# A change to a kernel

A Trainium2 kernel in Tile. Each change is traced through the code before it is run; then its result is given, and at the end why.

## The inputs

From the reference program:

~~~python
kernel_name = 'mk_macaron_d2_jaxref_r8_8c9dd1'
~~~

The reference program's inputs, by name, type and shape:

~~~text
L0_attn_x: float32 [4, 512, 128]
L0_attn_W_qkv: float32 [128, 3072]
L0_attn_RF: float32 [16, 64, 64]
L0_attn_W_out: float32 [1024, 128]
L0_attn_b_out: float32 [128]
L0_ffn_w_gate: float32 [16, 128]
L0_ffn_w1_e: float32 [16, 64, 128]
L0_ffn_w3_e: float32 [16, 64, 128]
L0_ffn_w2_e: float32 [16, 128, 64]
L0_ffn_w1_s: float32 [128, 128]
L0_ffn_w3_s: float32 [128, 128]
L0_ffn_w2_s: float32 [128, 128]
L1_attn_w_qkv: float32 [128, 3072]
L1_attn_w_o: float32 [1024, 128]
L1_attn_log_p: float32 [16, 1, 1]
L1_attn_log_a: float32 [16, 1, 1]
L1_attn_w1: float32 [32, 32]
L1_attn_b1: float32 [32]
L1_attn_w2: float32 [32, 16]
L1_attn_b2: float32 [16]
L1_ffn_Wg: float32 [128, 512]
L1_ffn_bg: float32 [512]
L1_ffn_Wu: float32 [128, 512]
L1_ffn_bu: float32 [512]
L1_ffn_Wd: float32 [512, 128]
L1_ffn_bd: float32 [128]
L1_ffn_Wq: float32 [128, 512]
L1_ffn_keys: float32 [4, 64, 2, 64]
L1_ffn_down_embed: float32 [512, 128]
L1_ffn_up_embed: float32 [512, 128]
~~~

## The kernel

This version passes the check below. Parts that the changes do not touch are left out, as marked.

~~~python
from contextlib import ExitStack
import numpy as np
import concourse.bass as bass
import concourse.tile as tile
from concourse import mybir
from concourse._compat import with_exitstack
from concourse.masks import make_identity
FP = mybir.dt.float32
AF = mybir.ActivationFunctionType
ALU = mybir.AluOpType
AX = mybir.AxisListType
PSUM = bass.MemoryType.PSUM
DRAM = bass.MemoryType.DRAM
P = 128
NB, SEQ, DIM = 4, 512, 128
NT = NB * SEQ // P
BT = SEQ // P
H, DH = 16, 64
NHP = H // 2
EPS_LN = 1e-5
NE, FE = 16, 64
NG = 4
NCH = NE * FE // P
PH, NK, TK, NX = 4, 64, 8, 512
NXC = NX // P
NEAR, NFAR = TK * NK, TK * TK
ALL = NEAR + NFAR
GQ = 8
XTOP = SEQ - GQ
RW = 640
KW = XTOP + P
GW = XTOP + 20
TW = XTOP + 72
ORDERED = {getattr(mybir.EngineType, e) for e in ("PE", "DVE", "Activation", "Pool")}
MASKED = -1.0e30
LOWEST = -3.0e38
TAKEN = -2.9e38
def bc(ap, axis, n):
    shape = list(ap.shape)
    shape.insert(axis, n)
    return ap.unsqueeze(axis).to_broadcast(shape)
def rows(q):
    a = q % 4 * 2 * H + q // 4
    return slice(a, a + 2 * H - 1, 2)
class Route:
    def __init__(u, net, i, sb, ps, tag, spare=False):
        u.net, u.nc, u.i, u.sb, u.ps, u.tag, u.spare = net, net.nc, i, sb, ps, tag, spare
    def best(u):
        nc, sb = u.nc, u.sb
        u.top8 = sb.tile([P, 2, PH, TK], FP, tag="best", name="best")
        for h in range(PH):
            nc.vector.max(u.top8[:, 1, h, :], u.sim[:, 1, h, :])
            nc.vector.max(u.top8[:, 0, h, :], u.sim[:, 0, h, TK:])
    def near(u):
        nc, sb = u.nc, u.sb
        u.al = sb.tile([P, PH, NEAR + 2 * NFAR], FP, tag="al", name="al")
        for h in range(PH):
            nc.gpsimd.tensor_tensor(
                u.al[:, h, :NEAR].rearrange("p (i j) -> p i j", j=NK),
                bc(u.sim[:, 0, h, :TK], 2, NK),
                bc(u.sim[:, 1, h], 1, TK),
                ALU.add,
            )
    def far(u):
        nc = u.nc
        for k, x in enumerate((u.top8[:, 0], u.sim[:, 0, :, :TK])):
            at = NEAR + k * NFAR
            nc.gpsimd.tensor_tensor(
                u.al[:, :, at : at + NFAR].rearrange("p h (i j) -> p h i j", j=TK),
                bc(x, 3, TK),
                bc(u.top8[:, 1], 2, TK),
                ALU.add,
            )
    def tops(u, *heads):
        if not heads[0]:
            u.top = u.sb.tile([P, PH, TK], FP, tag="top", name="top")
        for h in heads:
            u.nc.vector.max(u.top[:, h, :], u.al[:, h, NEAR:])
        if heads[-1] == PH - 1:
            u.least = u.sb.tile([P, PH], FP, tag="least", name="least")
            u.nc.vector.tensor_scalar(u.least, u.top[:, :, 0], -1.0, None, ALU.mult)
    def replace(u, *heads):
        if not heads[0]:
            u.rep = u.sb.tile([P, PH, ALL], FP, tag="rep", name="rep", bufs=1 if u.spare else 2)
        for h in heads:
            u.nc.vector.match_replace(
                u.rep[:, h, :], u.top[:, h, :], u.al[:, h, :ALL], LOWEST
            )
    def take(u, half):
        for h in (2 * half, 2 * half + 1):
            u.tops(h)
            u.replace(h)
    def norm8(u):
        nc, sb = u.nc, u.sb
        ex = sb.tile([P, PH, TK], FP, tag="ex", name="ex")
        u.z = sb.tile([P, PH], FP, tag="z", name="z")
# ... lines 97 to 105 left out
    def shift(u):
        nc = u.nc
        nc.vector.tensor_tensor(u.z, u.least, u.z, ALU.subtract)
    def exps(u):
        nc = u.nc
        if u.spare:
            u.wt = u.al[:, :, :ALL]
        else:
            u.wt = u.sb.tile([P, PH, ALL], FP, tag="wt", name="wt")
        for h in range(PH):
            nc.scalar.activation(
                u.wt[:, h, :], u.al[:, h, :ALL], AF.Exp, bias=u.z[:, h : h + 1]
            )
    def select(u):
        u.nc.vector.scalar_tensor_tensor(u.wt, u.rep, TAKEN, u.wt, ALU.is_lt, ALU.mult)
    def heads(u):
        nc, sb = u.nc, u.sb
        nc.gpsimd.tensor_tensor(u.wt[:, 0:2], u.wt[:, 0:2], u.wt[:, 2:4], ALU.add)
        u.ws = sb.tile([P, ALL + 1], FP, tag="ws", name="ws", bufs=1 if u.spare else 2)
        nc.gpsimd.tensor_tensor(u.ws[:, :ALL], u.wt[:, 0], u.wt[:, 1], ALU.add)
        x = u.net.xs[u.i]
        nc.gpsimd.tensor_tensor(x, x, u.net.bd, ALU.add)
    def last(u):
        nc = u.nc
        ws = u.ws
        nc.vector.tensor_reduce(
            ws[:, ALL : ALL + 1], ws[:, NEAR - 1 : ALL], AX.X, ALU.add
        )
        nc.vector.tensor_copy(ws[:, NEAR - 1 : NEAR], ws[:, ALL : ALL + 1])
    def turn(u):
        nc, ps = u.nc, u.ps
        u.pw = ps.tile([P, NXC, P], FP, tag=u.tag, name="pw")
        for c in range(NXC):
            nc.tensor.transpose(u.pw[:, c, :], u.ws[:, c * P : (c + 1) * P], u.net.ident)
        u.po = ps.tile([P, DIM], FP, tag=u.tag, name="po")
# ... lines 141 to 148 left out
    def weigh(u):
        nc, sb = u.nc, u.sb
        u.cT = sb.tile([P, NXC, P], FP, tag="cT", name="cT", bufs=1 if u.spare else 2)
        nc.vector.tensor_tensor(u.cT, u.pw, u.sP, ALU.mult)
    def finish(u):
        nc = u.nc
        for c in range(NXC):
            nc.tensor.matmul(
                u.po, u.cT[:, c, :], u.net.up[:, c, :], start=False, stop=(c == NXC - 1)
            )
    def add(u):
        u.net.residual(u.i, u.po, 0.5)
class Net:
    def __init__(self, ctx, tc, t):
        self.tc, self.nc, self.t = tc, tc.nc, t
        nc = self.nc
        const = ctx.enter_context(tc.tile_pool(name="const", bufs=1, reuse_waits="tile"))
        self.const = const
        self.xs, self.pinned = [], False
        self.tokens()
        self.ident = const.tile([P, P], FP, tag="ident", name="ident")
        make_identity(nc, self.ident)
        self.nhalf = const.tile([P, BT], FP, tag="nhalf", name="nhalf")
        nc.vector.memset(self.nhalf, -0.5)
    def tokens(self):
        x_tok = self.t["x"].flatten_outer_dims()
        for i in range(NT):
            xi = self.const.tile([P, DIM], FP, tag=f"x{i}", name=f"x{i}")
            eng = self.nc.sync if i % 2 else self.nc.scalar
            eng.dma_start(xi, x_tok[i * P : (i + 1) * P, :])
            self.xs.append(xi)
    def load(self, pool, name, shape, src, eng=None):
        w = pool.tile(shape, FP, tag=name, name=name)
        ins = (eng or self.nc.sync).dma_start(w, src)
        if self.pinned:
            self.tc.keep_in_program_order(ins)
        return w
    def evac(self, k, out, in_):
        if k % 2:
            self.nc.vector.tensor_copy(out, in_)
        else:
            self.nc.scalar.copy(out, in_)
    def norm_T(self, blk, sb, ps, ps_tag, keep=None):
        return self.norm_T_apply(blk, sb, ps, ps_tag, self.norm_T_stats(blk, sb), keep)
    def norm_T_stats(self, blk, sb):
        nc = self.nc
        st = sb.tile([P, BT, 6], FP, tag="ln_st", name="ln_st")
        mv = sb.tile([P, BT, 2], FP, tag="ln_mv", name="ln_mv")
        for i in range(BT):
            nc.vector.bn_stats(st[:, i, :], self.xs[blk * BT + i])
            nc.vector.bn_aggr(mv[:, i, :], st[:, i, :])
        ve = sb.tile([P, BT], FP, tag="ln_ve", name="ln_ve")
        nc.gpsimd.tensor_scalar(ve, mv[:, :, 1], EPS_LN, None, ALU.add)
        rs = sb.tile([P, BT], FP, tag="ln_rs", name="ln_rs")
        nc.gpsimd.tensor_tensor(rs, ve, self.nhalf, ALU.pow)
        return mv, rs
    def norm_T_apply(self, blk, sb, ps, ps_tag, stats, keep=None, bufs=2):
        nc = self.nc
        mv, rs = stats
        pt = ps.tile([P, SEQ], FP, tag=ps_tag, name="ln_pt")
        for i in range(BT):
            if keep is None:
                xn = sb.tile([P, DIM], FP, tag="ln_xn", name="ln_xn")
# ... lines 212 to 217 left out
        xT = sb.tile([P, SEQ], FP, tag="ln_xT", name="ln_xT", bufs=bufs)
        nc.scalar.copy(xT, pt)
        return xT
    def norm_stats(self, i, sb):
        nc = self.nc
        st = sb.tile([P, 6], FP, tag="lt_st", name="lt_st")
        mv = sb.tile([P, 2], FP, tag="lt_mv", name="lt_mv")
        nc.vector.bn_stats(st, self.xs[i])
        nc.vector.bn_aggr(mv, st)
        rs = sb.tile([P, 1], FP, tag="lt_rs", name="lt_rs")
        nc.gpsimd.tensor_scalar(rs, mv[:, 1:2], EPS_LN, None, ALU.add)
        nc.gpsimd.tensor_tensor(rs, rs, self.nhalf[:, 0:1], ALU.pow)
        return mv, rs
    def norm_apply(self, i, sb, stats):
        mv, rs = stats
        xn = sb.tile([P, DIM], FP, tag="lt_xn", name="lt_xn")
        self.nc.vector.tensor_scalar(xn, self.xs[i], mv[:, 0:1], rs, ALU.subtract, ALU.mult)
        return xn
    def norm_turn(self, xn, sb, ps, tag="mm", bufs=2):
        pt = ps.tile([P, P], FP, tag=tag, name="lt_pt")
        self.nc.tensor.transpose(pt, xn, self.ident)
        xT = sb.tile([P, P], FP, tag="lt_xT", name="lt_xT", bufs=bufs)
        self.nc.scalar.copy(xT, pt)
        return xT
    def spread(self, sb, sd, parts):
        nc = self.nc
        d = sd.tile([NE, SEQ], FP, tag="rows", name="rows")
        for a, rows in parts:
            nc.sync.dma_start(d[rows, :], a)
        w = sb.tile([P, NE // 2, SEQ], FP, tag="spread", name="spread")
        for o in range(2):
            at = d[o::2, :]
            at = bass.AP(at.tensor, at.offset, [[0, DH], *at.ap])
            nc.sync.dma_start(w[o * DH : (o + 1) * DH], at)
        return w
    def residual(self, i, psum, scale):
        self.nc.vector.scalar_tensor_tensor(self.xs[i], psum, scale, self.xs[i], ALU.mult, ALU.add)
    def moe_weights(self, pool):
        t = self.t
        self.wg0 = self.load(pool, "wg0", [P, NE], t["w_gateT"])
        self.w1 = self.load(pool, "w1", [P, NE * FE + P], t["w1T"])
        self.w3 = self.load(pool, "w3", [P, NE * FE + P], t["w3T"], self.nc.scalar)
        self.w2 = self.load(
            pool, "w2", [P, NCH + 1, DIM], t["w2T"].rearrange("(c p) h -> p c h", p=P)
        )
        self.tri = self.load(pool, "tri", [P, NE, NE], t["tri"].partition_broadcast(P))
    def moe(self, between=None):
        nc, tc = self.nc, self.tc
        with (
            tc.tile_pool(name="m_sb", bufs=2, reuse_waits="tile") as sb,
            tc.tile_pool(name="m_d", bufs=2, space=DRAM) as sd,
            tc.tile_pool(name="m_ps", bufs=5, space=PSUM, reuse_waits="tile") as ps,
            tc.tile_pool(name="m_ps1", bufs=1, space=PSUM, reuse_waits="tile") as ps1,
            tc.tile_pool(name="m_po", bufs=2, space=PSUM, reuse_waits="tile") as pso,
        ):
            def gate(blk):
                xT = self.norm_T(blk, sb, ps, "mm")
                pl = ps1.tile([P, BT, NE], FP, tag="gate", name="pl")
# ... lines 276 to 279 left out
                s = sb.tile([P, BT, NE], FP, tag="s", name="s")
                nc.scalar.activation(s, pl, AF.Sigmoid)
                s4 = s.rearrange("p t (g k) -> p (t g) k", k=NE // NG)
                hi = sb.tile([P, BT * NG, 2], FP, tag="hi", name="hi")
                lo = sb.tile([P, BT * NG, 2], FP, tag="lo", name="lo")
                nc.vector.tensor_tensor(hi, s4[:, :, 0:4:2], s4[:, :, 1:4:2], ALU.max)
                nc.vector.tensor_tensor(lo, s4[:, :, 0:4:2], s4[:, :, 1:4:2], ALU.min)
                m1 = sb.tile([P, BT * NG], FP, tag="m1", name="m1")
                m2 = sb.tile([P, BT * NG], FP, tag="m2", name="m2")
                m3 = sb.tile([P, BT * NG], FP, tag="m3", name="m3")
# ... lines 290 to 293 left out
                gs = sb.tile([P, BT, NG], FP, tag="gs", name="gs")
                nc.vector.tensor_tensor(gs.rearrange("p t g -> p (t g)"), m1, m2, ALU.add)
                def rank(v, n, tag):
                    gt = sb.tile([P, BT, n, n], FP, tag=f"gt{tag}", name="gt", bufs=1)
                    eq = sb.tile([P, BT, n, n], FP, tag=f"eq{tag}", name="eq", bufs=1)
                    other, own = bc(v, 2, n), bc(v, 3, n)
                    tri = bc(self.tri[:, :n, :n], 1, BT)
                    nc.vector.tensor_tensor(eq, other, own, ALU.is_equal)
                    nc.gpsimd.tensor_tensor(eq, eq, tri, ALU.mult)
                    nc.vector.tensor_tensor(gt, other, own, ALU.is_gt)
                    nc.gpsimd.tensor_tensor(gt, gt, eq, ALU.add)
                    r = sb.tile([P, BT, n], FP, tag=f"rk{tag}", name="rk")
                    nc.vector.tensor_reduce(r, gt, AX.X, ALU.add)
                    return r
                ok = rank(gs, NG, "g")
                nc.vector.tensor_scalar(ok, ok, 1.5, None, ALU.is_lt)
                mk = sb.tile([P, BT, NE], FP, tag="mk", name="mk")
# ... lines 311 to 316 left out
                w = sb.tile([P, BT, NE], FP, tag="wsel", name="w")
# ... lines 318 to 325 left out
                ws = sb.tile([P, BT], FP, tag="ws", name="ws")
# ... lines 327 to 330 left out
                pc = ps1.tile([NE, SEQ], FP, tag="gate", name="pcT")
                for i in range(BT):
                    nc.tensor.transpose(pc[:, i * P : (i + 1) * P], w[:, i, :], self.ident)
                cT = sb.tile([NE, SEQ], FP, tag="cT", name="cT")
                nc.vector.tensor_copy(cT, pc)
                return xT, self.spread(sb, sd, [(cT, slice(0, NE))])
            def experts(blk, xT, cw):
                hT = sb.tile([P, NCH + 1, SEQ], FP, tag="hT", name="hT")
                for c in range(NCH + 1):
                    pg = ps.tile([P, SEQ], FP, tag="mm", name="pg")
                    nc.tensor.matmul(pg, self.w1[:, c * P : (c + 1) * P], xT, start=True, stop=True)
                    pu = ps.tile([P, SEQ], FP, tag="mm", name="pu")
                    nc.tensor.matmul(pu, self.w3[:, c * P : (c + 1) * P], xT, start=True, stop=True)
                    g = sb.tile([P, SEQ], FP, tag="g", name="g", bufs=4)
# ... lines 345 to 350 left out
                for i in range(BT):
                    po = pso.tile([P, DIM], FP, tag="po", name="po")
# ... lines 353 to 367 left out
    def linear_loads(self, pool):
        t = self.t
        self.wqkT = self.load(
            pool, "wqkT", [P, 2 * NHP, DIM], t["W_qkT"].rearrange("(c p) i -> p c i", p=P)
        )
        self.rf = self.load(pool, "rf", [P, NHP, DH], t["RFp"])
        self.wvT = self.load(pool, "wvT", [P, NHP, DIM], t["W_vT"].rearrange("(c p) i -> p c i", p=P))
        self.wout = self.load(
            pool, "wout", [P, NHP, DIM], t["W_out"].rearrange("(c p) o -> p c o", p=P)
        )
    def linear_fold(self, pool):
        nc, tc = self.nc, self.tc
        self.wf = wf = pool.tile([P, 2, H * DH], FP, tag="wf", name="wf")
        self.wvo = wvo = pool.tile([P, NHP, 2, DIM], FP, tag="wvo", name="wvo")
        self.bout = self.load(pool, "bout", [P, DIM], self.t["b_out"].partition_broadcast(P))
        self.tiny = pool.tile([P, 1], FP, tag="tiny", name="tiny")
        nc.vector.memset(self.tiny, 1e-6)
        with tc.tile_pool(name="af_ps", bufs=4, space=PSUM, reuse_waits="tile") as ps:
            for s in range(2):
                for odd in range(2):
                    r = slice(odd * DH, (odd + 1) * DH)
                    pf = ps.tile([P, NHP, DH], FP, tag="pf", name="pf")
# ... lines 390 to 399 left out
                    pw = ps.tile([P, NHP // 2, DIM], FP, tag="pf", name="pw")
# ... lines 401 to 406 left out
    def linear_attn(self):
        nc, tc, wf = self.nc, self.tc, self.wf
        with (
            tc.tile_pool(name="a_w", bufs=1, reuse_waits="tile") as wp,
            tc.tile_pool(name="a_sb", bufs=2, reuse_waits="tile") as sb,
            tc.tile_pool(name="a_d", bufs=2, space=DRAM) as sd,
            tc.tile_pool(name="a_ps", bufs=5, space=PSUM, reuse_waits="tile") as ps,
            tc.tile_pool(name="a_po", bufs=3, space=PSUM, reuse_waits="tile") as pso,
        ):
            kbs = []
            for j in range(2):
                kb = wp.tile([P, NHP, 32], FP, tag=f"kb{j}", name=f"kb{j}")
                nc.gpsimd.memset(kb, 0.0)
                kbs.append(kb)
            def features(b):
                xn = sb.tile([P, BT, DIM + 1], FP, tag="xn", name="xn")
# ... lines 423 to 427 left out
                phk = sb.tile([P, BT, H * DH], FP, tag="phk", name="phk", bufs=1)
                for i in range(BT):
                    for half in range(2):
                        cols = slice(half * SEQ, (half + 1) * SEQ)
                        pk = ps.tile([P, SEQ], FP, tag="mm", name="pk")
# ... lines 433 to 439 left out
                phq = sb.tile([P, NHP, SEQ], FP, tag="phq", name="phq")
                for c in range(NHP):
                    pq = ps.tile([P, SEQ], FP, tag="mm", name="pq")
# ... lines 443 to 447 left out
                U = sb.tile([P, NHP, DIM + 1], FP, tag="U", name="U")
                c0 = 0
                for k, n in enumerate((3, 3, 2)):
                    pu = pso.tile([P, n, DIM + 1], FP, tag="po", name="pu")
# ... lines 452 to 469 left out
                pd = pso.tile([P, SEQ], FP, tag="po", name="pd")
# ... lines 471 to 481 left out
                rd = sb.tile([P, SEQ], FP, tag="rd", name="rd")
# ... lines 483 to 490 left out
            def output(b, phq, U, rn):
                UT = sb.tile([P, NHP, P], FP, tag="UT", name="UT", bufs=1)
                M = sb.tile([P, NHP, DIM], FP, tag="M", name="M")
                for half in range(2):
                    cs = range(half * 4, half * 4 + 4)
                    pt = ps.tile([P, 4, P], FP, tag="mm", name="pt")
# ... lines 497 to 499 left out
                    pm = ps.tile([P, 4, DIM], FP, tag="mm", name="pm")
# ... lines 501 to 515 left out
                for i in range(BT):
                    py = pso.tile([P, DIM], FP, tag="po", name="py")
# ... lines 518 to 530 left out
    def peer_weights(self, pool, soon):
        t, nc = self.t, self.nc
        D = NX
# ... lines 534 to 542 left out
        self.wsim = pool.tile([P, 2 * PH * NK], FP, tag="wsim", name="wsim")
        self.wqT = self.load(soon, "wqT", [P, PH, DIM], t["WqT"].rearrange("(c p) i -> p c i", p=P))
        self.kT = self.load(soon, "keysT", [P, PH, NK], t["keysT"])
    def peer_fold(self):
        nc, tc = self.nc, self.tc
        with tc.tile_pool(name="pf_ps", bufs=1, space=PSUM, reuse_waits="tile") as ps:
            for odd in range(2):
                r = slice(odd * NK, (odd + 1) * NK)
                pm = ps.tile([P, PH, NK], FP, tag=f"pm{odd}", name="pm")
                for k in range(PH):
                    nc.tensor.matmul(
                        pm[:, k, :], self.wqT[r, k, :], self.kT[r, k, :], start=True, stop=True
                    )
                dst = self.wsim.rearrange("p (k o n) -> p k o n", o=2, n=NK)
                nc.vector.tensor_copy(dst[:, :, odd, :], pm)
    def peer(self, then):
        nc, tc = self.nc, self.tc
        with (
            tc.tile_pool(name="p_sb", bufs=2, reuse_waits="tile") as sb,
            tc.tile_pool(name="p_ps", bufs=4, space=PSUM, reuse_waits="tile") as ps,
            tc.manual_schedule(engines=ORDERED),
        ):
            blocks = {}
            class Block:
                def __init__(u, blk):
                    u.blk, u.sims = blk, []
                    u.stats = self.norm_T_stats(blk, sb)
                def norm(u):
                    u.xT = self.norm_T_apply(u.blk, sb, ps, "mm", u.stats, bufs=1)
                    u.hT = sb.tile([P, NXC, SEQ], FP, tag="hT", name="hT")
                    u.sP = sb.tile([P, NXC, SEQ], FP, tag="sP", name="sP")
                def quarter(u, c):
                    pq = ps.tile([P, 2 * PH * NK], FP, tag="mm", name="psim")
# ... lines 576 to 578 left out
                    sim = sb.tile([P, 2, PH, NK], FP, tag="sim", name="sim", bufs=4)
# ... lines 580 to 582 left out
                    pg = ps.tile([P, SEQ], FP, tag="mm", name="pg")
                    nc.tensor.matmul(pg, self.wg[:, cols], u.xT, start=True, stop=True)
                    pd = ps.tile([P, SEQ], FP, tag="mm", name="pd")
                    nc.tensor.matmul(pd, self.downT[:, cols], u.xT, start=True, stop=True)
                    pu = ps.tile([P, SEQ], FP, tag="mm", name="pu")
                    nc.tensor.matmul(pu, self.wu[:, cols], u.xT, start=True, stop=True)
                    g = sb.tile([P, SEQ], FP, tag="g", name="g")
# ... lines 590 to 601 left out
            for i in range(-3, NT + 3):
# ... lines 603 to 625 left out
                a.best()
                e.add()
                f.stats(i - 1)
                a.near()
# ... lines 630 to 643 left out
                f.values_in(i - 2)
                if part == 1 and 0 < blk + 1 < NB:
                    blocks[blk + 1] = Block(blk + 1)
                if part == BT - 1 and 0 < blk + 1 < NB:
                    blocks[blk + 1].norm()
                d.last()
    def attn_weights(self, pool, first):
        t, nc = self.t, self.nc
        self.aw = self.load(first, "aw", [P, 3 * H * DH], t["a_w_qkv"])
        self.awo = self.load(pool, "awo", [P, NHP, DIM], t["a_w_o"].rearrange("(c p) o -> p c o", p=P))
        self.cos = self.load(first, "cos", [P, SEQ], t["cosT"])
        self.sin = self.load(first, "sin", [P, SEQ], t["sinT"])
        H2 = 2 * H
        self.w1s = pool.tile([P, H2], FP, tag="w1s", name="w1s")
        self.b1 = pool.tile([P, 1], FP, tag="b1", name="b1")
# ... lines 659 to 662 left out
        self.w2b = pool.tile([P, H, 2], FP, tag="w2b", name="w2b")
# ... lines 664 to 666 left out
    def distances(self, pool, sb, sd, keep):
        nc, t = self.nc, self.t
        self.kz = pool.tile([P, KW], FP, tag="kz", name="kz")
        R = RW // P * H
        lp = sb.tile([R, 2], FP, tag="lp", name="lp")
        b2 = sb.tile([R, 1], FP, tag="b2", name="b2")
# ... lines 673 to 675 left out
        def log1p(out, y, n, tag):
            u = sb.tile([R, n], FP, tag=f"u{tag}", name="u")
            d = sb.tile([R, n], FP, tag=f"d{tag}", name="d")
            nc.vector.tensor_scalar(u, y, 1.0, None, ALU.add)
            nc.vector.tensor_scalar(d, u, -1.0, 1e-30, ALU.add, ALU.max)
            nc.vector.reciprocal(d, d)
            nc.vector.tensor_tensor(d, d, y, ALU.mult)
            nc.scalar.activation(u, u, AF.Ln)
            nc.vector.tensor_tensor(out, u, d, ALU.mult)
        ab = sb.tile([R, 2], FP, tag="ab", name="ab")
        nc.vector.tensor_scalar(ab, lp, -1.0, None, ALU.mult)
        nc.vector.tensor_tensor(ab, ab, lp, ALU.min)
        nc.scalar.activation(ab, ab, AF.Exp)
        sp = sb.tile([R, 2], FP, tag="sp", name="sp")
        log1p(sp, ab, 2, "s")
        pos = sb.tile([R, 2], FP, tag="pos", name="pos")
        nc.vector.tensor_scalar_max(pos, lp, 0.0)
        nc.vector.tensor_tensor(sp, sp, pos, ALU.add)
        nc.vector.tensor_scalar(y, y, sp[:, 1:2], None, ALU.mult)
        r = sb.tile([R, P], FP, tag="r", name="r")
        log1p(r, y, P, "r")
        nc.vector.tensor_scalar(r, r, sp[:, 0:1], -1.0, ALU.mult, ALU.mult)
        r2 = sb.tile([R, P], FP, tag="r2", name="r2")
        nc.vector.tensor_scalar(r2, r, b2, None, ALU.add)
        nc.gpsimd.memset(r2[SEQ // P * H :, :], MASKED)
        rows1 = sd.tile([H, RW], FP, tag="rows1", name="rows1")
        rows2 = sd.tile([H, RW], FP, tag="rows2", name="rows2")
# ... lines 703 to 707 left out
        self.near = keep.tile([4, H, TW], FP, tag="near", name="near")
        for q in range(4):
            nc.sync.dma_start(self.near[q], rows1[:, 3 - q : 3 - q + TW])
    def peer_and_scores(self, sd):
        nc, tc = self.nc, self.tc
        with (
            tc.tile_pool(name="q_1", bufs=1, reuse_waits="tile") as s1,
            tc.tile_pool(name="q_sb", bufs=2, reuse_waits="tile") as sb,
            tc.tile_pool(name="q_s", bufs=4, reuse_waits="tile") as ss,
            tc.tile_pool(name="q_ps2", bufs=2, space=PSUM, reuse_waits="tile") as ps2,
        ):
            kT = {}
            class Tile:
                def __init__(u, n):
                    u.n, (u.b, u.ib) = n, divmod(n, BT)
                    u.J = (u.ib + 1) * P
                    u.stats = self.norm_stats(n, sb)
                def norm(u):
                    u.xn = self.norm_apply(u.n, sb, u.stats)
                def turned(u, ps):
                    u.xT = self.norm_turn(u.xn, sb, ps)
                def rotate(u, s, ps):
                    if not s:
                        dst = u.q = s1.tile([P, 4, 2, P], FP, tag="q", name="q")
                    else:
                        if not u.ib:
                            kT[u.b] = s1.tile([P, 4, 2, SEQ], FP, tag="k", name="k")
# ... lines 735 to 738 left out
                    for i in range(2):
                        p = ps.tile([P, 2, 2, P], FP, tag="mm", name="p")
# ... lines 741 to 749 left out
                        t1 = ss.tile([P, 2, 2, P], FP, tag="t1", name="t1", bufs=2)
                        t2 = ss.tile([P, 2, 2, P], FP, tag="t2", name="t2", bufs=2)
                        flat = [x.rearrange("p t a i -> p (t a) i") for x in (t1, t2, p)]
                        nc.vector.tensor_tensor(flat[0], flat[2], cos, ALU.mult)
                        nc.vector.tensor_tensor(flat[1], flat[2], sin, ALU.mult)
                        u.ts.append((t1, t2))
                def rotated(u, s):
                    for i, (t1, t2) in enumerate(u.ts):
                        to = u.dst[:, 2 * i : 2 * i + 2]
                        nc.gpsimd.tensor_tensor(to[:, :, 0], t1[:, :, 0], t2[:, :, 1], ALU.subtract)
                        nc.gpsimd.tensor_tensor(to[:, :, 1], t1[:, :, 1], t2[:, :, 0], ALU.add)
                def values_in(u, ps):
                    v = ss.tile([P, H * DH], FP, tag="st", name="v")
                    for half in range(2):
                        pv = ps.tile([P, SEQ], FP, tag="mm", name="pv")
                        w = slice((4 + half) * SEQ, (5 + half) * SEQ)
                        nc.tensor.matmul(pv, u.xT, self.aw[:, w], start=True, stop=True)
                        nc.scalar.copy(v[:, half * SEQ : (half + 1) * SEQ], pv)
                    u.v = sd.tile([P, H * DH], FP, tag="V", name="V")
                    nc.sync.dma_start(u.v, v)
                def scores(u, t):
                    J = u.J
                    if not t:
                        u.S = sd.tile([P, H, SEQ], FP, tag="S", name="S")
                    u.pq = pq = [ps2.tile([P, 2, SEQ], FP, tag="two", name="pq") for _ in range(2)]
# ... lines 775 to 785 left out
                def copies(u, t):
                    J = u.J
                    for o in range(2):
                        st = ss.tile([P, 2, SEQ], FP, tag="st", name="st")
                        x = u.pq[o][:, :, :J]
                        nc.scalar.mul(st[:, :, :J], x, DH**-0.5)
                        h = 4 * t + 2 * o
                        nc.sync.dma_start(u.S[:, h : h + 2, :J], st[:, :, :J])
            self.tiles = []
            class Then:
                def __init__(u, ps):
                    u.ps = ps
                def stats(u, n):
                    if 0 <= n < NT:
                        self.tiles.append(Tile(n))
                def norm(u, n):
                    if 0 <= n < NT:
                        self.tiles[n].norm()
                def turned(u, n):
                    if 0 <= n < NT:
                        self.tiles[n].turned(u.ps)
                def rotate(u, n, s):
                    if 0 <= n < NT:
                        self.tiles[n].rotate(s, u.ps)
                def rotated(u, n, s):
                    if 0 <= n < NT:
                        self.tiles[n].rotated(s)
                def scores(u, n, t):
                    if 0 <= n < NT:
                        self.tiles[n].scores(t)
                def copies(u, n, t):
                    if 0 <= n < NT:
                        self.tiles[n].copies(t)
                def values_in(u, n):
                    if 0 <= n < NT:
                        self.tiles[n].values_in(u.ps)
            self.peer(Then)
    def attn(self, out):
        nc, tc = self.nc, self.tc
        with (
            tc.tile_pool(name="t_1", bufs=1, reuse_waits="tile") as s1,
            tc.tile_pool(name="t_sb", bufs=2, reuse_waits="tile") as sb,
            tc.tile_pool(name="t_f", bufs=10, reuse_waits="tile") as sf,
            tc.tile_pool(name="t_e", bufs=2, reuse_waits="tile") as se,
            tc.tile_pool(name="t_d", bufs=4, space=DRAM) as sd,
            tc.tile_pool(name="t_ph", bufs=1, space=PSUM, reuse_waits="tile") as psh,
            tc.tile_pool(name="t_ps", bufs=4, space=PSUM, reuse_waits="tile") as ps,
            tc.manual_schedule(engines=ORDERED),
        ):
            vs = {}
            class Pair:
                def __init__(u, unit, g0):
                    u.unit, u.t, u.g0, u.n = unit, unit.t, g0, (4, 2, 1, 1)[unit.t.ib]
                    g1 = g0 + 2 * u.n - 1
                    u.gs = [g1 - k for k in range(2 * u.n)]
                    u.q0 = unit.q0 + g1 * GQ
                    u.J = u.t.ib * P + u.q0 + GQ
                    u.off = XTOP - u.t.ib * P - u.q0
                def load_hidden(u):
                    J, m = u.J, 4 * u.n
                    w = rows4.pop(0)
                    rows4.append(w)
                    if u.n == 1:
                        if w not in fixed:
                            fixed.append(w)
                            x = self.near
                            nc.sync.dma_start(
                                w[1::2],
                                bass.AP(x.tensor, x.offset, [[TW, 4 * H], [0, m], [1, GW]]),
                            )
                        x, to = u.t.S[u.q0 + 4 : u.q0 + 8], w[0::2, 0, u.off : u.off + J]
                        nc.sync.dma_start(
                            bass.AP(to.tensor, to.offset, [to.ap[0], [GW + 4, m], [1, J]]),
                            bass.AP(
                                x.tensor, x.offset, [[SEQ, 4 * H], [-4 * H * SEQ, m], [1, J]]
                            ),
                        )
                        ats = [u.off + 4 * s for s in range(m)]
                        u.G = [w[:, s : s + 1, a : a + J] for s, a in enumerate(ats)]
                        return
                    if w in fixed:
                        fixed.remove(w)
                    G = w.rearrange("p m j -> p (m j)")[:, : 4 * SEQ]
                    G = G.rearrange("p (m j) -> p m j", m=m)
                    for x, at, step in (
                        (u.t.S[u.q0 + 4 : u.q0 + 8], 0, -4 * H * SEQ),
                        (self.near[:, :, u.off :], u.off, 4),
                    ):
                        kind = int(step > 0)
                        pitch = (SEQ, TW)[kind]
                        nc.sync.dma_start(
                            G[kind::2, :, :J],
                            bass.AP(x.tensor, x.offset, [[pitch, 4 * H], [step, m], [1, J]]),
                        )
                    u.G = [G.rearrange("p (n s) w -> p s n w", s=4)[:, s, :, :J] for s in range(4)]
                def load(u):
                    J, m = u.J, 2 * u.n
                    u.F = sf.tile([P, m, SEQ // u.n], FP, tag="F", name="F")
                    for half in range(2):
                        x = u.t.S[u.q0 + 4 * half : u.q0 + 4 * half + 4]
                        nc.sync.dma_start(
                            u.F[half::2, :, :J],
                            bass.AP(
                                x.tensor, x.offset, [[SEQ, 4 * H], [-GQ * H * SEQ, m], [1, J]]
                            ),
                        )
                def masks(u):
                    J = u.J
                    base = self.kz[:, u.off : u.off + J]
                    win = bass.AP(base.tensor, base.offset, [base.ap[0], [GQ, 2 * u.n], [1, J]])
                    nc.gpsimd.tensor_tensor(u.F[:, :, :J], u.F[:, :, :J], win, ALU.add)
                    if J < u.t.J:
                        nc.gpsimd.memset(u.F[:, :, J : u.t.J], 0.0)
                def mix1(u, busy):
                    J, n, u.busy = u.J, u.n, busy
                    ph = psh.tile([P, 4, n, SEQ // n], FP, tag="four", name="ph")
                    for x in range(4):
                        for r in range(4):
                            at = slice(32 * r, 32 * (r + 1))
                            nc.tensor.matmul(
                                ph[32 * x : 32 * (x + 1), r, :, :J],
                                self.w1s[at],
                                u.G[x ^ 1][at],
                                start=True,
                                stop=True,
                                tile_position=(32 * r, 32 * x),
                            )
                    u.ht = sb.tile([P, 4, n, SEQ // n], FP, tag="ht", name="ht")
                    u.x, ht = ph[:, :, :, :J], u.ht[:, :, :, :J]
                    if busy:
                        nc.vector.tensor_copy(ht, u.x)
                        u.x = ht
                def gelu(u):
                    nc.scalar.activation(u.ht[:, :, :, : u.J], u.x, AF.Gelu, bias=self.b1)
                def mix2(u):
                    J = u.J
                    pf = [ps.tile([P, u.n, SEQ // u.n], FP, tag="one", name="pf") for _ in range(2)]
# ... lines 923 to 934 left out
                    for k, g in enumerate(u.gs):
                        F = u.F[:, k, :J]
                        nc.vector.tensor_tensor_reduce(
# ... lines 938 to 941 left out
                            -LOWEST,
                            ALU.add,
                            ALU.min,
                            mn[:, g : g + 1],
                        )
                def exps(u):
                    mn, sm = u.unit.mn, u.unit.sm
                    for k, g in enumerate(u.gs):
                        F = u.F[:, k, : u.J]
                        nc.scalar.activation(
                            F,
                            F,
                            AF.Exp,
                            bias=mn[:, g : g + 1],
                            scale=-1.0,
                            accum_out=sm[:, g : g + 1],
                        )
                def turn(u):
                    nj, m = u.t.ib + 1, 2 * u.n
                    if not u.g0:
                        wT = s1.tile([P, BT * H * DH], FP, tag="wT", name="wT")
# ... lines 963 to 966 left out
                    for j0 in range(0, nj, j1):
                        js = range(j0, min(j0 + j1, nj))
                        for s0 in range(0, m, w):
                            pt = ps.tile([P, SEQ], FP, tag="one", name="pt")
# ... lines 971 to 987 left out
            class Unit:
                def __init__(u, t, q0):
                    u.t, u.q0, u.nq = t, q0, P if t.ib < 2 else P // 2
                    u.ng = u.nq // GQ
                    u.mn = sb.tile([P, u.ng], FP, tag="mn", name="mn", bufs=3)
                    u.parts = [Pair(u, g) for g in range(0, u.ng, (8, 4, 2, 2)[t.ib])]
                def softmax(u):
                    u.sm = sb.tile([P, u.ng], FP, tag="sm", name="sm", bufs=2)
                    for p in u.parts:
                        p.exps()
                def invert(u):
                    nc.vector.reciprocal(u.sm, u.sm)
                def norms(u):
                    pn = ps.tile([u.ng, P], FP, tag="one", name="pn")
                    nc.tensor.transpose(pn, u.sm, self.ident)
                    sT = sb.tile([u.ng, H, 2, 4], FP, tag="sT", name="sT")
                    nc.vector.tensor_copy(sT, pn.rearrange("g (r h q) -> g h q r", h=H, q=2))
                    d = sd.tile([H, u.nq], FP, tag="sd", name="sd")
# ... lines 1006 to 1008 left out
                    u.rn = sb.tile([P, NHP, u.nq], FP, tag="rn", name="rn")
# ... lines 1010 to 1013 left out
                def values(u):
                    nj, nq = u.t.ib + 1, P // 2
                    if not u.q0:
                        u.t.aT = s1.tile([P, NHP, P], FP, tag="aT", name="aT")
                    for x in range(0, u.nq, nq):
                        po = ps.tile([P, NHP, nq], FP, tag="one", name="po")
# ... lines 1020 to 1036 left out
            def project(t):
                py = ps.tile([P, DIM], FP, tag="one", name="py")
                for c in range(NHP):
                    nc.tensor.matmul(
                        py,
                        t.aT[:, c, :],
                        self.awo[:, c, :],
                        start=(c == 0),
                        stop=(c == NHP - 1),
                    )
                self.residual(t.n, py, 1.0)
            rows4 = [s1.tile([P, 4, GW], FP, tag=f"rows4_{k}", name="rows4") for k in range(3)]
            fixed = []
            class Experts(Route):
                def __init__(u, i):
                    Route.__init__(u, self, i, se, ps, "one", True)
                    u.stats = self.norm_stats(i, se)
                def norm(u):
                    u.xn = self.norm_apply(u.i, se, u.stats)
                def turned(u):
                    u.xT = self.norm_turn(u.xn, se, ps, "one", 4)
                def keys(u):
                    pq = ps.tile([P, 2 * PH * NK], FP, tag="one", name="psim")
                    nc.tensor.matmul(pq, u.xT, self.wsim, start=True, stop=True)
                    u.sim = se.tile([P, 2, PH, NK], FP, tag="sim", name="sim", bufs=1)
                    nc.scalar.copy(u.sim.rearrange("p a h k -> p (a h k)"), pq)
                def dense(u):
                    u.pd = pd = psh.tile([P, 4, NXC, P], FP, tag="four", name="pd")
# ... lines 1065 to 1073 left out
                    u.sP = se.tile([P, NXC, P], FP, tag="sP", name="sP", bufs=1)
                    u.hT = se.tile([P, NXC, P], FP, tag="hT", name="hT", bufs=1)
# ... lines 1076 to 1080 left out
                def gate(u):
                    for c in range(NXC):
                        nc.vector.scalar_tensor_tensor(
                            u.hT[:, c, :],
                            u.pd[:, 2, c, :],
                            self.bu[:, c : c + 1],
                            u.hT[:, c, :],
                            ALU.add,
                            ALU.mult,
                        )
                def store(u):
                    nc.sync.dma_start(out[u.i * P : (u.i + 1) * P, :], self.xs[u.i])
                    stored.append(u.i)
            units = [Unit(t, q) for t in self.tiles for q in range(0, P, P if t.ib < 2 else P // 2)]
            pairs = [p for u in units for p in u.parts]
            todo, middle, weights, late, stored = {}, {}, {}, {}, []
            def at(k, f, *a):
                todo.setdefault(k, []).append((f, a))
            waiting, mixed, turns = list(pairs), {}, []
            ready, routed, last_u = [], None, None
            dense, turned, busy, k = -1, 0, False, 0
            def load(n):
                if n < len(pairs):
                    pairs[n].load_hidden()
                    pairs[n].load()
            def values_of(t):
                v = s1.tile([P, H * DH], FP, tag="v", name="v", bufs=6)
                nc.sync.dma_start(v, t.v)
                vs[t.n] = v
            def finished(t):
                u = Experts(t.n)
                at(k + 1, u.norm)
                end(k + 1, u.turned)
                end(k + 4, ready.append, u)
            def end(k, f, *a):
                late.setdefault(k, []).append((f, a))
            def run(todo):
                for f, a in todo.pop(k, ()):
                    f(*a)
            load(0)
            load(1)
            waiting[0].masks()
            while len(stored) < NT:
                if waiting and dense != k:
                    load(len(pairs) - len(waiting) + 2)
                second = mixed.pop(k - 2, None)
                if second and second is second.unit.parts[0] and not second.unit.q0:
                    values_of(second.t)
                if second and not second.busy:
                    second.mix2()
                run(todo)
                if turns and turns[0][1] <= k:
                    p = turns.pop(0)[0]
                    p.turn()
                    if p is p.unit.parts[-1]:
                        n = max(k + 1, p.unit.end + 5)
                        at(n, p.unit.values)
                        if p.unit.q0 + p.unit.nq == P:
                            at(n + 1, project, p.t)
                            end(n + 1, finished, p.t)
                run(middle)
                if second and second.busy:
                    second.mix2()
                first = None
                if dense == k:
                    last_u.dense()
                    middle.setdefault(k + 1, []).insert(0, (last_u.gate, ()))
                elif waiting:
                    first = waiting.pop(0)
                    first.mix1(busy)
                    mixed[k], busy = first, False
                run(weights)
                if first:
                    first.gelu()
                    if waiting:
                        waiting[0].masks()
                run(late)
                full = second.unit if second and second is second.unit.parts[-1] else None
                experts = fresh = None
                if routed and k >= routed.soonest and (full or not waiting and not mixed):
                    experts, routed = routed, None
                busy = busy or full is not None or experts is not None
                if not routed and ready:
                    routed = fresh = ready.pop(0)
                    fresh.soonest = k + 4
                    fresh.keys()
                if experts:
                    nc.scalar.preload_act_table_set("natural_log_exp_and_others")
                    experts.norm8()
                if full:
                    full.softmax()
                    full.end = k + int(experts is not None)
                    late.setdefault(full.end + 2, []).insert(0, (full.invert, ()))
                    at(full.end + 3, full.norms)
                    if dense == k + 1 and waiting:
                        dense = k + 2
                    turns.extend((p, k + 2) for p in full.parts)
                if experts:
                    u = last_u = experts
                    dense, turned = (k + 3 if waiting else max(k + 1, turned)), k + 7
                    weights[k + 1] = [(u.replace, (2, 3)), (u.shift, ()), (u.exps, ())]
                    end(k + 4, u.select)
                    end(k + 4, u.heads)
                    end(k + 6, u.last)
                    middle.setdefault(k + 7, []).extend(
                        (g, ()) for g in (u.turn, u.weigh, u.finish)
                    )
                    end(k + 7, u.add)
                    at(k + 11, u.store)
                if fresh:
                    u = fresh
                    end(k + 1, u.near)
                    at(k + 2, u.best)
                    end(k + 2, u.far)
                    end(k + 3, u.tops, 0, 1, 2, 3)
                    end(k + 4, u.replace, 0, 1)
                k += 1
@with_exitstack
def net(ctx: ExitStack, tc: tile.TileContext, t: dict, out: bass.AP):
    nc = tc.nc
    n = Net(ctx, tc, t)
    aw = ctx.enter_context(tc.tile_pool(name="aw", bufs=1, reuse_waits="tile"))
    pw = ctx.enter_context(tc.tile_pool(name="pw", bufs=1, reuse_waits="tile"))
    nd = ctx.enter_context(tc.tile_pool(name="nd", bufs=1, space=DRAM))
    projections = ExitStack()
    qw = projections.enter_context(
        tc.tile_pool(name="qw", bufs=1, side="right", reuse_waits="tile")
    )
    with tc.tile_pool(name="mw", bufs=1, reuse_waits="tile") as mw:
        n.moe_weights(mw)
        with (
            tc.tile_pool(name="lw", bufs=1, reuse_waits="tile") as lw,
            tc.tile_pool(name="k_sb", bufs=1, reuse_waits="tile") as ks,
            tc.tile_pool(name="k_d", bufs=1, space=DRAM) as kd,
        ):
            def between(ps):
                n.pinned = True
                n.distances(aw, ks, kd, nd)
                n.linear_loads(lw)
                n.peer_weights(pw, mw)
                n.attn_weights(aw, qw)
                n.pinned = False
            n.moe(between)
            n.linear_fold(mw)
# ... lines 1225 to 1227 left out
    with tc.tile_pool(name="sd", bufs=NT, space=DRAM) as sd:
# ... lines 1229 to 1231 left out
def rope_tables():
    f = np.float32
    inv = f(1.0) / np.power(f(10000.0), np.arange(0, DH, 2, dtype=f) / f(DH))
    ang = np.outer(np.arange(SEQ, dtype=f), inv).astype(f).T
    return np.concatenate([np.cos(ang)] * 4), np.concatenate([np.sin(ang)] * 4)
def laid_out(i):
    def cat(*a):
        return np.concatenate(a, axis=1)
# ... lines 1240 to 1271 left out
def kernel(**inputs):
    import concourse.bacc as bacc
    from concourse.bass_utils import run_bass_kernel_spmd as run
    nc = bacc.Bacc("TRN2", target_bir_lowering=False, num_devices=1)
    arrays, t = {}, {}
    for name, a in laid_out({k: np.asarray(v) for k, v in inputs.items()}).items():
        arrays[f"in_{name}_dram"] = a
        dt = mybir.dt.from_np(a.dtype)
        t[name] = nc.dram_tensor(f"in_{name}_dram", a.shape, dt, kind="ExternalInput").ap()
    out = nc.dram_tensor("out_0_dram", (NB, SEQ, DIM), FP, kind="ExternalOutput").ap()
# ... lines 1282 to 1286 left out
~~~

## The check

Each version is built for the chip and then run in the instruction-level simulator with its race detector on. The run must end, and the outputs must be finite and agree with the reference within bounds. A version can fail by a data race, a semaphore race, a deadlock, NaN or inf, wrong values, a read of memory that it has not written, or a refusal by the build. The simulator fills memory that was never written with NaN and refuses most reads of bytes that still belong to an earlier tile. Tile gives a tile its slot at its first write; tiles of one tag take their slots in the order in which the code first writes them, while other ready work may be reordered; a deadlock over slots is found when the kernel is built. The race detector takes semaphore waits and drains, with what follows from them, as order. Queue order serves between TensorE's matmuls and transposes, except in the row-tile case below; on another engine it does not order a compute instruction's write after an earlier compute instruction's read, whatever the distance. It also counts as data races, when nothing orders them, two engines on one PSUM bank and 32-partition quadrant, reads included; two matmuls from different row tiles of one tiling mode into one bank and quadrant; and two Pool instructions in which different Q7 cores both read or both write the same 16 partitions, the cores being counted from each operand's start partition. A wait on an engine's compute instruction covers its earlier compute instructions. Most reads of SBUF or PSUM bytes last written under another tensor's name are refused, padding included.

## Change 1, to the kernel above

~~~diff
--- before.py
+++ after.py
@@ -1098,7 +1098,7 @@
                 todo.setdefault(k, []).append((f, a))
             waiting, mixed, turns = list(pairs), {}, []
             ready, routed, last_u = [], None, None
-            dense, turned, busy, k = -1, 0, False, 0
+            dense, turned, burst, busy, k = -1, 0, -9, False, 0
             def load(n):
                 if n < len(pairs):
                     pairs[n].load_hidden()
@@ -1110,8 +1110,8 @@
             def finished(t):
                 u = Experts(t.n)
                 at(k + 1, u.norm)
-                end(k + 1, u.turned)
-                end(k + 4, ready.append, u)
+                end(k + 2 if waiting else k + 1, u.turned)
+                end(k + 5 if waiting else k + 1, ready.append, u)
             def end(k, f, *a):
                 late.setdefault(k, []).append((f, a))
             def run(todo):
@@ -1123,7 +1123,7 @@
             while len(stored) < NT:
                 if waiting and dense != k:
                     load(len(pairs) - len(waiting) + 2)
-                second = mixed.pop(k - 2, None)
+                second = mixed.pop(k, None)
                 if second and second is second.unit.parts[0] and not second.unit.q0:
                     values_of(second.t)
                 if second and not second.busy:
@@ -1148,7 +1148,7 @@
                 elif waiting:
                     first = waiting.pop(0)
                     first.mix1(busy)
-                    mixed[k], busy = first, False
+                    mixed[k + (3 if k in (burst + 1, burst + 2) else 2)], busy = first, False
                 run(weights)
                 if first:
                     first.gelu()
@@ -1162,7 +1162,7 @@
                 busy = busy or full is not None or experts is not None
                 if not routed and ready:
                     routed = fresh = ready.pop(0)
-                    fresh.soonest = k + 4
+                    fresh.soonest = k + (5 if waiting else 4)
                     fresh.keys()
                 if experts:
                     nc.scalar.preload_act_table_set("natural_log_exp_and_others")
@@ -1176,16 +1176,18 @@
                         dense = k + 2
                     turns.extend((p, k + 2) for p in full.parts)
                 if experts:
-                    u = last_u = experts
-                    dense, turned = (k + 3 if waiting else max(k + 1, turned)), k + 7
+                    u, burst = experts, k
+                    last_u = u
+                    dense, turned = (k + 3 if waiting else max(k + 1, turned)), k + (7 if waiting else 5)
                     weights[k + 1] = [(u.replace, (2, 3)), (u.shift, ()), (u.exps, ())]
-                    end(k + 4, u.select)
-                    end(k + 4, u.heads)
-                    end(k + 6, u.last)
-                    middle.setdefault(k + 7, []).extend(
+                    n = 0 if waiting else 1
+                    end(k + 4 - n, u.select)
+                    end(k + 4 - n, u.heads)
+                    end(k + 6 - 2 * n, u.last)
+                    middle.setdefault(k + 7 - 2 * n, []).extend(
                         (g, ()) for g in (u.turn, u.weigh, u.finish)
                     )
-                    end(k + 7, u.add)
+                    end(k + 7 - 2 * n, u.add)
                     at(k + 11, u.store)
                 if fresh:
                     u = fresh
~~~

### Trace

1. The hunks in order.
 - Hunk 1 adds the counter `burst = -9`.
 - Hunk 2 moves `turned` and `ready.append` in `finished` to k+2 and k+5, or both to k+1 once `waiting` is empty.
 - Hunk 3 pops `mixed` at key k, not k-2.
 - Hunk 4 stores a pair at k+2, or at k+3 when k is `burst + 1` or `burst + 2`.
 - Hunk 5 makes `soonest` k+5 while pairs wait.
 - Hunk 6 records `burst`, and shortens the tail's steps by n = 1 or 2n.
 - Tags reached: "ht" (t_sb, 2 slots), "four" (1 PSUM slot), "one" (4), "F" (10), "mn" (3), and the se tags. Shapes and semaphores are not edited directly.

2. Unit sizes. `nq` is 128 for ib 0 and 1, else 64; `ng` is 16 or 8; the steps are (8, 4, 2, 2). An ib 0 tile therefore has one unit of 2 pairs, ib 1 one unit of 4, ib 2 and ib 3 two units of 4 each. A batch has 22 pairs. Numbering them P0 up: t0 = P0-1, t1 = P2-5, t2 = P6-13, t3 = P14-21, t4 = P22-23, t5 = P24-27. `Then.stats` appends tiles in increasing n, so this is also the order of `pairs`.

3. First trips. k=0: P0 goes to mixed[2]. k=1: P1 to mixed[3]. k=2: P0 is `second`. k=3: P1 is `second` and `full`, `end` = 3, turns due at 5. P0 and P1 turn at k=5 and 6. At k=6 n = max(7, 8) = 8, so `finished` runs late at k=9. Then `norm` is at 10, `turned` at late 11, `ready.append` at late 14. The order norm, transpose, keys holds, so hunk 2 is sound here.

4. First burst. At k=14 e0 becomes `routed` with `soonest` = 19. With no dense trip yet, Pn is first at k=n and second at n+2, so fulls fall at 7, 11, 15 and 19 (P17). At k=19 `full` and k >= 19 hold: experts fires, `burst` = 19, `dense` = 22. t1 turned at 9 to 12 and finished at 14, so e1 is appended at late 19 and becomes `routed` in the same trip, with `soonest` = 24.

5. Do the delayed keys collide there? P18 is at 20 and P19 at 21. k=20: P20 to mixed[23]. k=21: P21 to mixed[24]. k=22 is the dense trip: no first and no second. k=23: P20 is second and P22 goes to mixed[25]. Every key is distinct, and the skipped key 22 matches the dense trip. In this burst the mapping is a clean shift.

6. Second burst. k=24: second is P21, the last pair of t3's second unit, so `full`; P23 goes to mixed[26]. e1 is routed and k >= 24, so experts fires again: `burst` = 24, `dense` = 27. k=25: second is P22; P24 goes to mixed[28] (burst+1). k=26: second is P23, which is `parts[-1]` of t4's two-pair unit, so `full`; P25 was stored in mixed[29] (burst+2).

7. Does anything move the dense trip? The unchanged line `if dense == k + 1 and waiting:` followed by `dense = k + 2` holds at k=26 with dense = 27, giving dense = 28. At k=27 the test `dense == k` is false and pairs wait, so P26 is popped and mixed. k=27 is not 25 or 26, so the key is 27+2 = 29. That is P25's key: `mixed[29] = P26` overwrites P25. Under the former code each key was its own k and this could not occur.

8. What happens to P25? Nothing else in `mixed` holds it. Its mix1 and gelu ran at k=26, but `second.mix2()` is never called for it. It stays in `unit.parts`. P27, the last pair of that unit, still arrives as `second`, so `full.softmax()` runs `p.exps()` over all four parts, P25 included. The dropped pair is not a last part, so this overwrite does not keep the unit from finishing.

9. Which bytes does that read? P25 has g0 = 4, n = 2, g1 = 7, gs = [7, 6, 5, 4]. `exps` reads `bias=mn[:, g : g + 1]` for those columns. The only printed writer of `mn` is `tensor_tensor_reduce` in mix2, ending in `mn[:, g : g + 1]`, once per g of its own pair. P24 writes 3..0, P26 11..8, P27 15..12. Columns 4..7 of this unit's `mn` have no writer. Tag "mn" has 3 slots and this is the eighth unit, so the slot was used by an earlier unit, and whatever is there is another tile's data, or was never written. Some lines of mix2 are left out, but no pair's gs covers another's columns.

10. Does a slot deadlock come earlier? Tag "ht" has 2 slots. At k=27 P24's ht is held until its mix2 at 28, and P26 needs a slot. P25's ht has no printed accessor after its gelu at k=26, so it is released and P26 can take that slot, since slots come from a free pool. Were slots handed out strictly by rotation, P26's DVE copy (busy is set by the full at 26) would wait for P24's mix2, which is behind the `norms` transpose at 28, which waits for `invert` on DVE behind that copy. That would be a cycle, but it needs rotation in place of free slots; it remains a second possibility.

11. "F" slots: at k=27 the load is of P28, while P19 to P27 are unturned, P18 having turned at 26; that is 10 of 10. At k=28 there is no load because it is dense. At k=29 P21 to P29 make 9. It fits.

12. The tail. With n = 1, select and heads are at late k+3 and last at late k+4, turn at middle k+5, add at late k+5, store at k+11. `replace` (2,3), `shift` and `exps` are at weights k+1, before select; heads is queued behind select. The order of producers and consumers is kept. `dense` = max(k+1, turned) with `turned` = k+5 also keeps gate (dense+1) before weigh in the printed order, as far as dense, whose body is partly left out, shows.

13. Weighing. The lost P25 is fixed by Python bookkeeping, so it occurs on every schedule, and its consequence is a bias read of mn columns 4 to 7 that the tile never received. The refusal should precede any comparison of values. A slot cycle at build is possible but rests on slot rotation. The forecast is a read of unwritten or stale tile bytes.

Verdict before the run: it reads memory that it has not written, or goes out of bounds (chance of passing: 4 in 100).

### Result

The version read memory that it had not written, or went out of bounds.

~~~text
RuntimeError: Attempt to read data for sbuf tensor mn_6532 (id: 1036) accessed memory that's potentially conflicting with
  - mn_6529 (line 992, id: 1033)
~~~

## Trying a fix

Steps 7 to 9 found it: `mixed[29] = P26` drops P25, whose mn columns stay unwritten. The message's exps read through mn_6532 therefore meets bytes of mn_6529, three mn tiles earlier, as three slots allow. The skipped pop must follow the moved dense trip.

~~~diff
--- before.py
+++ after.py
@@ -1149,5 +1149,5 @@
                     first = waiting.pop(0)
                     first.mix1(busy)
-                    mixed[k + (3 if k in (burst + 1, burst + 2) else 2)], busy = first, False
+                    mixed[k + (3 if burst < k < dense else 2)], busy = first, False
                 run(weights)
                 if first:
@@ -1175,4 +1175,5 @@
                     if dense == k + 1 and waiting:
                         dense = k + 2
+                        mixed[k + 1] = mixed.pop(k + 2)
                     turns.extend((p, k + 2) for p in full.parts)
                 if experts:
~~~

At k=26 P24 moves from key 28 to 27; P25 keeps 29, P26 gets 30, and dense trip 28 has no second. Keys stay distinct. P24's mix2 precedes P26's mix1, so two ht slots suffice, where only lengthening P26's delay would need three. F peaks at its 10 slots over the trips counted. The main risk is a later slot or order fault, in the tail or left-out lines. Chance of passing: 77 in 100.

The patched version passed the check.

The run confirms that distinct keys close the fault; it was not run on a chip. It does not test the two hunks apart. The patch cures the fault and keeps the shift: P24 returns to its two-trip delay, since the slid dense trip moves the skipped second to 28. In "the message's exps read", exps is inferred from the printed `bias`; the message names no instruction. Popping the pairs in order of entry, and none on a dense trip, might avoid the re-keying; that was not run.

## Why change 1 failed

The deciding rule is the checker's: most reads of bytes that still belong to an earlier tile are refused, this bias read among them. The collision that leads there is in the code, because a dictionary holds one pair per key. The passing kernel was protected by `mixed[k]`, one key per trip, popped at `k - 2`, wherever the dense trip fell. A chip would be harmed: P25's scores are never mixed and its bias is stale (not run).

The trace in hindsight. The forecast was right, and by the real cause. Steps 6 to 8 decided it, and their trips and keys recount; the patched version, with distinct keys, passed.

Step 12 is false in "with `turned` = k+5 also keeps gate (dense+1) before weigh": `max(k+1, turned)` reads the earlier burst's `turned`, before the same statement stores k+5. With k+5 the gate would fall at k+6, after `weigh` at k+5. The order itself holds: the earlier burst lies at least four trips back, so in the tail `dense` is at most k+3 and the gate at most k+4.

Step 9 rested partly on left-out `mix2` lines; the message supports it, and settles its "or was never written" as another tile's data. Step 10's slot cycle did not occur in the failing version: the build ended and the simulator ran. The patched version does not show it either, since there P24's `mix2` comes at k=27, before P26's `mix1`.

To carry over. When a schedule's dictionary key changes from the trip number to a computed due trip, check that no two entries get the same key, above all where another line can move the trip the offset was chosen for.
